# A change to a kernel

A Trainium2 kernel in raw Bass. Each change is traced through the code before it is run; then its result is given, and at the end why.

## The inputs

From the reference program:

~~~python
kernel_name = 'mk_xattn_ffn_d1_seqx_r8_200a4c'
~~~

The reference program's inputs, by name, type and shape:

~~~text
x: float32 [4, 256, 128]
ctx_1024: float32 [4, 256, 128]
L0_ffn_gate_w: float32 [128, 8]
L0_ffn_gate_b: float32 [8]
L0_ffn_w1: float32 [8, 128, 512]
L0_ffn_w3: float32 [8, 128, 512]
L0_ffn_w2: float32 [8, 512, 128]
~~~

## The kernel

This version passes the check below. Parts that the changes do not touch are left out, as marked.

~~~python
from contextlib import ExitStack
import numpy as np
import concourse.bass as bass
from concourse import mybir
P = 128
BATCH, SEQ, D = 4, 256, 128
HEADS, HEAD_DIM = 16, 8
EXPERTS, FFN, TOP_K = 8, 512, 2
EPS = 1e-5
TILES = BATCH * SEQ // P
TPB = SEQ // P
GROUPS = HEADS // 4
ROWS = 32
QK_COLS = 3 * HEAD_DIM
MAX_COL = QK_COLS + 4
VCOLS = HEAD_DIM + 1
VHIGH = 4 * VCOLS
VROWS = 2 * VHIGH
HALF = HEADS // 2
SCORE_COLS = SEQ + P
FT = FFN // P
TOKENS = BATCH * SEQ
CHUNK = 512
CHUNKS = TOKENS // CHUNK
UNITS = 2 * CHUNKS * FT
LAG = 3
def constants():
    def high(a):
        bits = np.ascontiguousarray(a, np.float32).view(np.uint32).astype(np.uint64)
        return ((bits + 0x800) & 0xFFFFF000).astype(np.uint32).view(np.float32)
# ... lines 31 to 44 left out
def build(nc, x, ctx_in, gate_w, gate_b, w1, w3, w2, consts, out, c_dram):
    F32, F32R, BF16 = mybir.dt.float32, mybir.dt.float32r, mybir.dt.bfloat16
    ALU, ACT, AX = mybir.AluOpType, mybir.ActivationFunctionType, mybir.AxisListType
    ds = bass.ds
    with ExitStack() as stack:
        def sb(name, shape, dt=F32):
            return stack.enter_context(nc.sbuf_tensor(name, shape, dt))
        def sem(name):
            return stack.enter_context(nc.semaphore(name))
# ... lines 54 to 65 left out
        w1_sb = sb("w1_sb", [P, EXPERTS * FFN])
        w3_sb = sb("w3_sb", [P, EXPERTS * FFN])
        w2_sb = sb("w2_sb", [P, EXPERTS * FFN])
# ... lines 69 to 90 left out
        x_mid = sb("x_mid", [P, TILES, D])
# ... lines 92 to 103 left out
        wh = [[sb(f"wh{m}_{i}", [P, FFN], F32R) for m in range(3)] for i in range(2)]
        wl = [[sb(f"wl{m}_{i}", [P, FFN], F32R) for m in range(3)] for i in range(2)]
# ... lines 106 to 112 left out
        banks = stack.enter_context(nc.psum_tensor("banks", [P, 8, 512], F32))
        s1 = banks[:, 0:2]
        s2 = [banks[:, 2:4], banks[:, 4:6]]
        pv = banks[:, 6]
        misc = banks[:, 7]
# ... lines 118 to 121 left out
        w_sb = (w1_sb, w3_sb, w2_sb)
        first_s1 = ((s1, banks[:, 5:7]), (banks[:, 2:4], s1), (banks[:, 5:7], s1))
        by_scores = s1[:, :, SCORE_COLS:SCORE_COLS + VROWS]
        in_misc = misc[:, 0:TPB * VROWS].rearrange("p (t c) -> p t c", t=TPB)
        def diagonal(bank):
            return bank.rearrange("p (a b) -> p a b", b=SEQ)[:, :, 0:P]
        const_in = sem("const_in")
        first_in = sem("first_in")
        k_loaded = sem("k_loaded")
        v_loaded = sem("v_loaded")
        rest_in = sem("rest_in")
        gate_in = sem("gate_in")
        w_in = sem("w_in")
        comb_out = sem("comb_out")
        comb_in = [sem(f"comb_in{i}") for i in range(2)]
        out_sem = sem("out_sem")
        dve_chain = sem("dve_chain")
        pool_chain = sem("pool_chain")
        masks_ready = sem("masks_ready")
# ... lines 141 to 152 left out
        q_max_ready = sem("q_max_ready")
        s2_done = [sem(f"s2_done{i}") for i in range(2)]
        exp_done = [sem(f"exp_done{i}") for i in range(2)]
        low_done = [sem(f"low_done{i}") for i in range(2)]
        pv_done = [sem(f"pv_done{i}") for i in range(2)]
        pv_kept = sem("pv_kept")
        pv_turned = [sem(f"pv_turned{i}") for i in range(2)]
        attn_done = [sem(f"attn_done{i}") for i in range(2)]
        x_norm_ready = sem("x_norm_ready")
        x_turned = sem("x_turned")
        xh_ready = sem("xh_ready")
        xl_ready = sem("xl_ready")
        gate_ready = sem("gate_ready")
        logits_done = sem("logits_done")
# ... lines 167 to 171 left out
        w_first_high = sem("w_first_high")
        w_first = sem("w_first")
        w_high = sem("w_high")
# ... lines 175 to 182 left out
        summed = [sem(f"summed{i}") for i in range(2)]
        y_turned = sem("y_turned")
        y_ready = sem("y_ready")
        def after(n):
            return n + 1
        block = stack.enter_context(nc.Block())
        X_PIECES = ((0, 4), (4, 6), (6, 8))
        LAST = BATCH - 1
        PAIRS = EXPERTS // 2
        @block.sync
        def _(sp):
            tiled = lambda a: a.rearrange("(n p) d -> p n d", p=P)
            sp.dma_start(x_in[:, 0:TPB], tiled(x)[:, 0:TPB]).then_inc(first_in, 16)
            sp.dma_start(k_in[:], tiled(ctx_in)[:, 0:TPB]).then_inc(k_loaded, 16)
            sp.dma_start(v_in[:], tiled(ctx_in)[:, 0:TPB]).then_inc(v_loaded, 16)
            sp.dma_start(x_in[:, TPB:], tiled(x)[:, TPB:]).then_inc(rest_in, 16)
            sp.dma_start(gate_sb[:], gate_w).then_inc(gate_in, 16)
            sp.dma_start(bias_sb[:], gate_b.partition_broadcast(P)).then_inc(gate_in, 16)
            for w_sb_, w in ((w1_sb, w1), (w3_sb, w3)):
                sp.dma_start(w_sb_[:].rearrange("p (e f) -> p e f", e=EXPERTS),
                             w.rearrange("e d f -> d e f")).then_inc(w_in, 16)
            sp.dma_start(w2_sb[:].rearrange("p (n d) -> p n d", d=D),
                         w2.rearrange("(n p) d -> p n d", p=P)).then_inc(w_in, 16)
            with sp.Fori(1, BATCH) as b:
                sp.wait_ge(k_nat_ready, b)
                sp.dma_start(k_in[:], tiled(ctx_in)[:, ds(TPB * b, TPB)]).then_inc(k_loaded, 16)
                sp.wait_ge(v_ready[0], b)
                sp.wait_ge(v_ready[1], b)
                sp.dma_start(v_in[:], tiled(ctx_in)[:, ds(TPB * b, TPB)]).then_inc(v_loaded, 16)
            sp.wait_ge(comb_turned, 1)
            for q in range(P // 32):
                sp.dma_start(c_dram[:, 32 * q:32 * q + 32].rearrange("(c i) j -> i c j", i=32),
                             comb_t[32 * q:32 * q + 32, :].rearrange("i (c j) -> i c j", j=32))\
                    .then_inc(comb_out, 16)
            sp.wait_ge(comb_out, 16 * (P // 32))
            rows = c_dram.rearrange("(e n) t -> e (n t)", e=EXPERTS)
            def load_comb(i, e):
                sp.dma_start(comb_all[i][:], rows[ds(e, 1), :].rearrange("a t -> (a t)")
                             .partition_broadcast(P)).then_inc(comb_in[i], 16)
# ... lines 222 to 236 left out
        def _(pe):
            for s in (*pv_done, *pv_turned, up_done, *down_done):
                pe.sem_inc(s, 1)
            def stack_group(g, bank):
                for nat, at in ((q_nat, 0), (k_nat, SEQ)):
                    for t in range(TPB):
                        src = nat[:, t * HEADS + 4 * g:t * HEADS + 4 * g + 4, :]
                        last = nc.tensor.transpose(bank[:, at + t * P:at + (t + 1) * P],
                                                   src.rearrange("p h r -> p (h r)"), ident)
                last.then_inc(stacked, 1)
            def masked(banks_, mask):
                for j in range(2):
                    nc.tensor.matmul(diagonal(banks_[:, j]), cb[:, 0, :],
                                     mask.unsqueeze(1).broadcast_to([P, 2, P]),
                                     start=True, stop=False, skip_group_check=True)
            def rows_of(half, j):
                return slice(ROWS * (2 * half + j), ROWS * (2 * half + j + 1))
            def scores_for_maxima(g, half, s1=s1):
                masked(s1, cb[:, 1, :])
                for j in range(2):
                    q, k = qk_t[rows_of(half, j), g, 0, :], qk_t[rows_of(half, j), g, 1, :]
                    nc.tensor.matmul(s1[:, j, P:P + SEQ], q[:, P:SEQ], k[:, 0:SEQ],
                                     start=False, stop=False, skip_group_check=True)
                for j in range(2):
                    q, k = qk_t[rows_of(half, j), g, 0, :], qk_t[rows_of(half, j), g, 1, :]
                    last = nc.tensor.matmul(s1[:, j, 0:P], q[:, 0:P], k[:, 0:P],
                                            start=False, stop=True, skip_group_check=True)
                last.then_inc(s1_done[half], 1)
            def scores_for_exp(g, half):
                masked(s2[half], cb[:, 2, :])
                for j in range(2):
                    q, k = q_max_t[rows_of(half, j), g, :], qk_t[rows_of(half, j), g, 1, :]
                    nc.tensor.matmul(s2[half][:, j, 0:SEQ], k[:, 0:P], q[:, 0:SEQ],
                                     start=False, stop=False, skip_group_check=True)
                for j in range(2):
                    q, k = q_max_t[rows_of(half, j), g, :], qk_t[rows_of(half, j), g, 1, :]
                    last = nc.tensor.matmul(s2[half][:, j, SEQ:SEQ + P], k[:, P:SEQ], q[:, P:SEQ],
                                            start=False, stop=True, skip_group_check=True)
                last.then_inc(s2_done[half], 1)
# ... lines 276 to 290 left out
            def turn_max():
                for t in range(TPB):
                    last = nc.tensor.transpose(misc[:, t * P:(t + 1) * P],
                                               max_nat[:, t].rearrange("p h r -> p (h r)"), ident)
                last.then_inc(max_turned, 1)
            def turn_values(grp, to):
                for t in range(TPB):
                    for i in range(2):
                        last = nc.tensor.matmul(to[:, t, i * VHIGH:(i + 1) * VHIGH],
                                                o_t[:, 2 * grp + i, t * P:(t + 1) * P], fold,
                                                start=True, stop=True)
                last.then_inc(pv_turned[grp], 1)
            def turn_x(tiles):
                for i, t in enumerate(tiles):
                    last = nc.tensor.transpose(misc[:, i * P:(i + 1) * P], x_norm[:, t, :], ident)
                last.then_inc(x_turned, 1)
# ... lines 307 to 332 left out
            pe.wait_ge(max_done[0], 3)
            pe.wait_ge(stack_kept, GROUPS)
            scores_for_exp(0, 1)
            def sequence(b, last_one):
                for g in range(GROUPS):
                    n = 4 * b + g
                    more = [not last_one or g + ahead < GROUPS for ahead in range(4)]
                    if more[1]:
                        pe.wait_ge(q_max_ready, n + 2)
                        pe.wait_ge(exp_done[0], after(n + 1))
                        scores_for_exp((g + 1) % GROUPS, 0)
                    if more[3]:
                        pe.wait_ge(max_done[1], n + 3)
                        if g == 0:
                            pe.wait_ge(attn_done[1], after(b))
                        pe.wait_ge(stack_kept, n + 4)
                        scores_for_maxima((g + 3) % GROUPS, 0)
                    pe.wait_ge(pv_kept, after(n))
                    if not last_one and g == 2:
                        turn_values(0, by_scores)
                    if last_one and g == 2:
                        pe.wait_ge(xl_ready, 1)
                        turn_values(0, in_misc)
                    if last_one and g == 3:
                        pe.wait_ge(exp_done[0], after(n + 1))
                        pe.wait_ge(w_first, 2)
                        up(0, 0, 0)
                    if g % 2 == 0:
                        pe.wait_ge(v_ready[g // 2], b + 1)
                    pe.wait_ge(low_done[0], n + 1)
                    values(g, 0)
                    if more[2]:
                        pe.wait_ge(max_split, n + 3)
                        pe.wait_ge(stack_kept, GROUPS * BATCH if last_one else n + 4)
                        turn_max()
                    if more[1]:
                        pe.wait_ge(exp_done[1], after(n + 1))
                        scores_for_exp((g + 1) % GROUPS, 1)
                    pe.wait_ge(low_done[1], n + 1)
                    values(g, 1)
                    if more[3]:
                        pe.wait_ge(max_done[0], n + 4)
                        if g == 2:
                            pe.wait_ge(attn_done[0], after(b + 1))
                        scores_for_maxima((g + 3) % GROUPS, 1)
                        if g == GROUPS - 1:
                            pe.wait_ge(pv_kept, after(n + 1))
                            turn_values(1, by_scores)
                    if not last_one:
                        if g == 0:
                            pe.wait_ge(q_nat_ready, b + 2)
                            pe.wait_ge(k_nat_ready, b + 2)
                        pe.wait_ge(q_max_ready, n + 3)
                        stack_group(g, misc)
                    if last_one and g == 1:
                        pe.wait_ge(q_max_ready, n + 3)
                        pe.wait_ge(x_norm_ready, 1)
                        turn_x(range(4))
                    if last_one and g == 2:
                        pe.wait_ge(attn_done[0], after(b + 1))
                        pe.wait_ge(x_norm_ready, 2)
                        turn_x(range(4, 6))
                    if last_one and g == 3:
                        up(1, 0, 0)
                        pe.wait_ge(xl_ready, 2)
                        pe.wait_ge(pv_kept, after(n + 1))
                        turn_values(1, in_misc)
            def gate(tiles):
                for t in tiles:
                    o = misc[:, SEQ + t * EXPERTS:SEQ + (t + 1) * EXPERTS]
                    at = slice(t * P, (t + 1) * P)
                    nc.tensor.matmul(o, xh[:, at], gate_hl[:, 0, :], start=True, stop=False)
                    nc.tensor.matmul(o, xh[:, at], gate_hl[:, 1, :], start=False, stop=False)
                    last = nc.tensor.matmul(o, xl[:, at], gate_hl[:, 0, :], start=False, stop=True)
                return last
            def up(k, base, pair):
                i, c, j = k // (CHUNKS * FT) % 2, k // FT % CHUNKS, k % FT
                n = k % UNITS
                turn = base + k // 2
                if c == 0 and j == 0 and k:
                    pe.wait_ge(w_split[i], after(3 * (pair + k // UNITS - 1 + i) + 1))
                xs = slice(c * CHUNK, (c + 1) * CHUNK)
                js = slice(j * P, (j + 1) * P)
                for m, ps in ((0, g_ps[n % 2]), (1, u_ps[n % 2])):
                    if m == 0:
                        pe.wait_ge(silu_done[n % 2], after(turn))
                    else:
                        if c == 0 and j == 0 and k:
                            pe.wait_ge(w_split[i], after(3 * (pair + k // UNITS - 1 + i) + 2))
                        pe.wait_ge(mul_done[n % 2], after(turn))
                    nc.tensor.matmul(ps, wh[i][m][:, js], xh[:, xs], start=True, stop=False)
                    nc.tensor.matmul(ps, wh[i][m][:, js], xl[:, xs], start=False, stop=False)
                    last = nc.tensor.matmul(ps, wl[i][m][:, js], xh[:, xs], start=False, stop=True)
                last.then_inc(up_done, 1)
            def down(k, pair):
# ... lines 428 to 436 left out
                nc.tensor.matmul(d_ps[c], wh[i][2][:, js], l, start=False, stop=False)
                nc.tensor.matmul(d_ps[c], wl[i][2][:, js], h, start=False,
                                 stop=j == FT - 1).then_inc(down_done[k % 4], 1)
            with pe.Fori(0, LAST) as b:
                sequence(b, False)
            sequence(LAST, True)
            up(2, 0, 0)
            pe.wait_ge(attn_done[1], after(BATCH))
            pe.wait_ge(gate_ready, 1)
            gate(range(6))
            pe.wait_ge(x_norm_ready, 3)
            turn_x(range(6, 8))
            pe.wait_ge(xl_ready, 3)
            gate(range(6, 8)).then_inc(logits_done, 1)
            pe.wait_ge(w_first, 3)
            with pe.Fori(0, PAIRS - 1) as pair:
                for k in range(UNITS):
                    up(k + LAG, UNITS // 2 * pair, pair)
                    down(k, pair)
            pair = PAIRS - 1
# ... lines 457 to 460 left out
            for c in range(CHUNKS):
                pe.wait_ge(summed[c], after(EXPERTS))
                for t in range(CHUNK // P):
                    last = nc.tensor.transpose(banks[:, 6 + c, t * P:(t + 1) * P],
# ... lines 465 to 467 left out
        def _(act):
            for s in (*exp_done, pv_kept, *silu_done):
                act.sem_inc(s, 1)
            act.dma_start(cf[:], consts).then_inc(const_in, 16)
            act.wait_ge(k_loaded, 16)
            k_src = k_in[:].rearrange("p n (h c) -> p (n h) c", c=HEAD_DIM)
            nc.scalar.activation(k_rows[:, :, 2, :].bitcast(F32R), k_src, ACT.Copy)
            nc.scalar.activation(k_rows[:, :, 0, :].bitcast(F32R), k_src, ACT.Copy)
            act.wait_ge(const_in, 16)
            nc.scalar.activation(k_nat[:, :, QK_COLS:ROWS], k_const, ACT.Copy)\
                .then_inc(k_high, 1)
            def keep_stack(g, bank, count):
                act.wait_ge(stacked, count)
                nc.scalar.activation(qk_t[:, g].rearrange("p a t -> p (a t)"), bank,
                                     ACT.Copy).then_inc(stack_kept, 1)
            def exponentials(g, half, n):
                act.wait_ge(s2_done[half], n + 1)
                if not (isinstance(n, int) and n == 0):
                    act.wait_ge(low_done[half], n)
                    act.wait_ge(pv_done[half], after(n - 1))
                src = s2[half][:, :, 0:SCORE_COLS]
                nc.scalar.activation(probs[half][:], src, ACT.Exp)
                nc.scalar.activation(p_high[g % 2][half][:], src, ACT.Exp)\
                    .then_inc(exp_done[half], 1)
            for g, bank in enumerate((misc, banks[:, 2], banks[:, 3], banks[:, 4])):
                keep_stack(g, bank, g + 1)
            for half in range(2):
                exponentials(0, half, 0)
            def keep_sums(g, b, n):
                act.wait_ge(pv_done[1], after(n + 1))
                act.wait_ge(pv_turned[g // 2], after(b))
                nc.scalar.activation(o_t[:, g, :], pv[0:VROWS, 0:SEQ], ACT.Copy)\
                    .then_inc(pv_kept, 1)
            def sequence(b, last_one):
                for g in range(GROUPS):
                    n = 4 * b + g
                    if last_one and g == GROUPS - 1:
                        silu_unit(0, 0)
                        keep_sums(g, b, n)
                        silu_unit(1, 0)
                    elif g == GROUPS - 1:
                        exponentials(g + 1, 0, n + 1)
                        keep_sums(g, b, n)
                        exponentials(g + 1, 1, n + 1)
                    else:
                        exponentials(g + 1, 0, n + 1)
                        exponentials(g + 1, 1, n + 1)
                        keep_sums(g, b, n)
                    if last_one and g < 3:
                        act.wait_ge(w_in, 48)
                        nc.scalar.activation(wh[0][g][:], w_sb[g][:, 0:FFN], ACT.Copy)\
                            .then_inc(w_first_high, 1)
                    if not last_one:
                        keep_stack(g, misc, n + GROUPS + 1)
                    if last_one and g in (1, 2):
                        keep_x(g - 1)
            def keep_x(piece):
                act.wait_ge(x_turned, piece + 1)
                lo, hi = X_PIECES[piece]
                nc.scalar.activation(xh[:, lo * P:hi * P], misc[:, 0:(hi - lo) * P],
                                     ACT.Copy).then_inc(xh_ready, 1)
            def silu_unit(k, pair):
                act.wait_ge(up_done, after(UNITS * pair + k + 1))
                act.wait_ge(mul_done[k % 2], after(UNITS // 2 * pair + k // 2))
                nc.scalar.activation(silu[k % 2][:], g_ps[k % 2], ACT.Silu)\
                    .then_inc(silu_done[k % 2], 1)
            def high_unit(k, pair):
                act.wait_ge(mul_done[k % 2], after(UNITS // 2 * pair + k // 2 + 1))
                act.wait_ge(down_done[k % 4], after(UNITS // 4 * pair + k // 4))
                nc.scalar.activation(hh[k % 4][:], hid[k % 2][:], ACT.Copy)\
                    .then_inc(hh_done[k % 4], 1)
            with act.Fori(0, LAST) as b:
                sequence(b, False)
            sequence(LAST, True)
            high_unit(0, 0)
            keep_x(2)
            act.wait_ge(shifted, 1)
            nc.scalar.activation(prob[:], logits[:], ACT.Exp).then_inc(gate_exp, 1)
            with act.Fori(0, PAIRS - 1) as pair:
                for k in range(UNITS):
                    silu_unit(k + 2, pair)
                    high_unit(k + 1, pair)
# ... lines 550 to 556 left out
        def _(pool):
# ... lines 558 to 560 left out
            def link(ins, base=0):
                pool_steps[0] += 1
                ins.then_inc(pool_chain, 1)
                pool.wait_ge(pool_chain, base + pool_steps[0])
            def none(n):
                return zeros[:, 0:n * HEAD_DIM].rearrange("p (n c) -> p n c", c=HEAD_DIM)
            k_src = k_in[:].rearrange("p n (h c) -> p (n h) c", c=HEAD_DIM)
            def low_keys():
                nc.gpsimd.tensor_tensor(k_rows[:, :, 1, :].bitcast(F32R), k_src,
                                        k_rows[:, :, 0, :], ALU.subtract).then_inc(k_nat_ready, 1)
            def keys(b, base):
                pool.wait_ge(k_loaded, 16 * b + 16)
                nc.gpsimd.tensor_tensor(k_rows[:, :, 2, :].bitcast(F32R), k_src,
                                        none(TPB * HEADS), ALU.add)
                link(nc.gpsimd.tensor_tensor(k_rows[:, :, 0, :].bitcast(F32R), k_src,
                                             none(TPB * HEADS), ALU.add), base)
                low_keys()
            def parts(t, grp, low):
                first = (t * HEADS + grp * HALF) * VROWS + (VHIGH if low else 0)
                flat = v_pad[:, first:first + 4 * (VROWS + VCOLS)]\
                    .rearrange("p (h c) -> p h c", c=VROWS + VCOLS)[:, :, 0:VCOLS]
                flat2 = v_pad[:, first + 4 * VROWS:first + 4 * VROWS + 4 * (VROWS + VCOLS)]\
                    .rearrange("p (h c) -> p h c", c=VROWS + VCOLS)[:, :, 0:VCOLS]
                return flat, flat2
            def value_columns(b, grp, base):
                pool.wait_ge(v_loaded, 16 * b + 16)
                for low in (False, True):
                    for t in range(TPB):
                        for i, dst in enumerate(parts(t, grp, low)):
                            at = (2 * grp + i) * 4 * HEAD_DIM
                            src = v_in[:, t, at:at + 4 * HEAD_DIM]\
                                .rearrange("p (h c) -> p h c", c=HEAD_DIM)
                            if low:
                                last = nc.gpsimd.tensor_tensor(
                                    dst[:, :, 0:HEAD_DIM], src,
                                    parts(t, grp, False)[i][:, :, 0:HEAD_DIM].bitcast(F32),
                                    ALU.subtract)
                            else:
                                last = nc.gpsimd.tensor_tensor(dst[:, :, 0:HEAD_DIM], src,
                                                               none(4), ALU.add)
                    if not low:
                        link(last, base)
                last.then_inc(v_ready[grp], 1)
            def low_probs(g, n):
                pool.wait_ge(exp_done[0], after(n + 1))
                nc.gpsimd.tensor_tensor(p_low[g % 2][0][:], probs[0][:],
                                        p_high[g % 2][0][:].bitcast(F32), ALU.subtract)\
                    .then_inc(low_done[0], 1)
            def inverse_root(tiles, count):
                pool.wait_ge(var_ready, count)
                nc.gpsimd.tensor_tensor(rstd[:, tiles], veps[:, tiles], power[:, tiles], ALU.pow)\
                    .then_inc(rstd_ready, 1)
            nc.gpsimd.memset(power[:], -0.5)
            link(nc.gpsimd.memset(zeros[:], 0.0))
            nc.gpsimd.memset(v_pad[:].bitcast(F32), 0.0).then_inc(pool_chain, 1)
            pool_steps[0] += 1
            inverse_root(slice(0, TPB), 1)
            pool.wait_ge(k_high, 1)
            low_keys()
            pool.wait_ge(pool_chain, 2)
            for t in range(TPB):
                for grp in range(2):
                    for dst in parts(t, grp, False):
                        nc.gpsimd.memset(dst[:, :, HEAD_DIM:VCOLS].bitcast(F32), 1.0)
            value_columns(0, 0, 0)
            low_probs(0, 0)
            value_columns(0, 1, 0)
            inverse_root(slice(TPB, TILES), 2)
            nc.gpsimd.memset(acc[:], 0.0)
            def sequence(b, last_one, base):
                for g in range(GROUPS):
                    n = 4 * b + g
                    if not last_one and g == 0:
                        pool.wait_ge(stacked, n + GROUPS)
                        keys(b + 1, base)
                    if not (last_one and g == GROUPS - 1):
                        low_probs(g + 1, n + 1)
                    if not last_one and g % 2:
                        pool.wait_ge(pv_done[1], after(n + 1))
                        value_columns(b + 1, g // 2, base)
                    if last_one and g == 0:
                        inverse_root(slice(0, TPB * LAST), 3)
                    if last_one and g < 3:
                        pool.wait_ge(w_first_high, g + 1)
                        nc.gpsimd.tensor_tensor(wl[0][g][:], w_sb[g][:, 0:FFN],
                                                wh[0][g][:].bitcast(F32), ALU.subtract)\
                            .then_inc(w_first, 1)
            before = pool_steps[0]
            with pool.Fori(0, LAST) as b:
                pool_steps[0] = before
                sequence(b, False, 3 * b)
            assert pool_steps[0] == before + 3
            sequence(LAST, True, 0)
            inverse_root(slice(TPB * LAST, TILES), 4)
            def low_unit(k, pair):
                pool.wait_ge(hh_done[k % 4], UNITS // 4 * pair + k // 4 + 1)
                pool.wait_ge(down_done[k % 4], after(UNITS // 4 * pair + k // 4))
                nc.gpsimd.tensor_tensor(hl[k % 4][:], hid[k % 2][:], hh[k % 4][:].bitcast(F32),
                                        ALU.subtract).then_inc(hl_done[k % 4], 1)
            def add_chunk(c, count):
                pool.wait_ge(scaled[c], after(count))
                pool.wait_ge(summed[c], after(count - 1))
                nc.gpsimd.tensor_tensor(acc[:, c, :], acc[:, c, :], part[c][:], ALU.add)\
                    .then_inc(summed[c], 1)
            def experts(pair, last_one):
                for k in range(UNITS):
                    if not (last_one and k + LAG + 2 >= UNITS):
                        low_unit(k + LAG + 2, pair)
                    if k % FT == FT - 1:
                        add_chunk(k // FT % CHUNKS, 2 * pair + k // (FT * CHUNKS) + 1)
# ... lines 671 to 676 left out
        def _(dve):
# ... lines 678 to 680 left out
            def link(ins, base=0):
                steps[0] += 1
                ins.then_inc(dve_chain, 1)
                dve.wait_ge(dve_chain, base + steps[0])
# ... lines 685 to 687 left out
            def moments(src, tiles, scale, base):
                for t in tiles:
                    last = nc.vector.bn_stats(bn[:, t, :], src[:, t, :])
                link(last, base)
                for t in tiles:
                    last = nc.vector.bn_aggr(stats[:, 2 * t:2 * t + 2], bn[:, t, :])
                link(last, base)
                at = slice(tiles[0], tiles[-1] + 1)
                nc.vector.tensor_scalar(veps[:, at], var[:, at], EPS, scale, ALU.add, ALU.mult)\
                    .then_inc(var_ready, 1)
# ... lines 698 to 705 left out
            def queries(b_next, base):
                for t in range(TPB):
                    at = TPB * b_next + t
                    last = nc.vector.tensor_scalar(
                        q_norm[:, t, :], x_in[:, ds(at, 1), :].rearrange("p a d -> p (a d)"),
                        stats[:, ds(2 * at, 1)], rstd[:, ds(at, 1)],
                        ALU.subtract, ALU.mult)
                link(last, base)
                src = q_norm[:].rearrange("p n (h c) -> p (n h) c", c=HEAD_DIM)
                rows = q_nat[:, :, 0:QK_COLS].rearrange("p n (r c) -> p n r c", c=HEAD_DIM)
                link(nc.vector.tensor_copy(
                    rows[:, :, 0:2, :].bitcast(F32R),
                    src.unsqueeze(2).broadcast_to([P, TPB * HEADS, 2, HEAD_DIM])), base)
                nc.vector.tensor_tensor(rows[:, :, 2, :].bitcast(F32R), src, rows[:, :, 0, :],
                                        ALU.subtract).then_inc(q_nat_ready, 1)
            def maxima(half, count, s1=s1):
                if half == 0 and not (isinstance(count, int) and count == 1):
                    dve.wait_ge(max_split, count - 1)
                dve.wait_ge(s1_done[half], count)
                hs = slice(2 * half, 2 * half + 2)
                nc.vector.tensor_reduce(neg_max[:, 0, hs], s1[:, :, 0:P], AX.X, ALU.max,
                                        negate=True)
                return nc.vector.tensor_reduce(neg_max[:, 1, hs], s1[:, :, P:P + SEQ], AX.X,
                                               ALU.max, negate=True).then_inc(max_done[half], 1)
            def split_maxima(base, count):
                if not (isinstance(count, int) and count == 1):
                    dve.wait_ge(max_turned, count - 1)
                dve.wait_ge(max_done[0], count)
                dve.wait_ge(max_done[1], count)
                link(nc.vector.tensor_copy(max_nat[:, :, :, MAX_COL].bitcast(F32R), neg_max[:]),
                     base)
                nc.vector.tensor_tensor(max_nat[:, :, :, MAX_COL + 1].bitcast(F32R), neg_max[:],
                                        max_nat[:, :, :, MAX_COL], ALU.subtract)\
                    .then_inc(max_split, 1)
            def place_maxima(g, count):
                dve.wait_ge(max_turned, count)
                dve.wait_ge(stack_kept, count)
                nc.vector.tensor_tensor(q_max_t[:, g, :], misc[:, 0:SEQ],
                                        qk_t[:, g, 0, :].bitcast(F32), ALU.add)\
                    .then_inc(q_max_ready, 1)
            def finish_heads(b, grp, base, turned):
                dve.wait_ge(pv_turned[grp], after(b + 1))
                o = turned.rearrange("p t (h c) -> p t h c", c=VCOLS)
                link(nc.vector.reciprocal(r_den[:], o[:, :, :, HEAD_DIM]), base)
                nc.vector.tensor_tensor(
                    attn[:], o[:, :, :, 0:HEAD_DIM],
                    r_den[:].unsqueeze(3).broadcast_to([P, TPB, HALF, HEAD_DIM]), ALU.mult)\
                    .then_inc(attn_done[grp], 1)
            def add_residual(b, grp):
                dve.wait_ge(attn_done[grp], after(b + 1))
                cols = slice(grp * HALF * HEAD_DIM, (grp + 1) * HALF * HEAD_DIM)
                return nc.vector.tensor_tensor(
                    x_mid[:, ds(TPB * b, TPB), cols], attn[:].rearrange("p t h c -> p t (h c)"),
                    x_in[:, ds(TPB * b, TPB), cols], ALU.add)
            def low_probs(g, n):
                dve.wait_ge(exp_done[1], after(n + 1))
                nc.vector.tensor_tensor(p_low[g % 2][1][:], probs[1][:],
                                        p_high[g % 2][1][:].bitcast(F32), ALU.subtract)\
                    .then_inc(low_done[1], 1)
# ... lines 765 to 774 left out
            def x_mid_normalised(tiles, count):
                dve.wait_ge(rstd_ready, count)
                for t in tiles:
                    last = nc.vector.tensor_scalar(x_norm[:, t, :], x_mid[:, t, :],
                                                   stats[:, 2 * t:2 * t + 1], rstd[:, t:t + 1],
                                                   ALU.subtract, ALU.mult)
                    if t in (3, 5, 7):
                        last.then_inc(x_norm_ready, 1)
            def low_x(piece):
                dve.wait_ge(xh_ready, piece + 1)
                lo, hi = X_PIECES[piece]
                nc.vector.tensor_tensor(xl[:, lo * P:hi * P], misc[:, 0:(hi - lo) * P],
                                        xh[:, lo * P:hi * P].bitcast(F32),
                                        ALU.subtract).then_inc(xl_ready, 1)
            def keep_logits():
                dve.wait_ge(logits_done, 1)
                nc.vector.tensor_tensor(
                    logits[:],
                    misc[:, SEQ:SEQ + TILES * EXPERTS].rearrange("p (t e) -> p t e", e=EXPERTS),
                    bias_sb[:].unsqueeze(1).broadcast_to([P, TILES, EXPERTS]), ALU.add)\
                    .then_inc(logits_kept, 1)
            def sequence(b, last_one, per):
                base = per * b
                for g in range(GROUPS):
                    n = 4 * b + g
                    more = [not last_one or g + ahead < GROUPS for ahead in range(4)]
                    low_probs(g, n)
                    if last_one and g == 2:
                        low_x(0)
                    if last_one and g == 3:
                        low_x(1)
                        multiply(0, 0)
                    if more[3]:
                        if not last_one and g == 2:
                            dve.wait_ge(pv_turned[0], after(b + 1))
                        maxima(0, n + 4)
                    if more[2]:
                        place_maxima((g + 2) % GROUPS, n + 3)
                    if not last_one and g == 0:
                        dve.wait_ge(stacked, 4 * b + GROUPS)
                        queries(b + 1, base)
                    if g >= 2:
                        finish_heads(b, g - 2, base, in_misc if last_one else by_scores)
                    if more[3]:
                        maxima(1, n + 4)
                        split_maxima(base, n + 4)
                    if g >= 2:
                        last = add_residual(b, g - 2)
                    if last_one and g == 0:
                        moments(x_mid, range(TPB * LAST), 1.0, base)
                    if last_one and g == 1:
                        x_mid_normalised(range(TPB * LAST), 3)
                        dve.wait_ge(gate_in, 32)
                        link(nc.vector.tensor_copy(gate_hl[:, 0, :], gate_sb[:]), base)
                        nc.vector.tensor_tensor(gate_hl[:, 1, :], gate_sb[:],
                                                gate_hl[:, 0, :].bitcast(F32),
                                                ALU.subtract).then_inc(gate_ready, 1)
                return last
            def multiply(k, pair):
                dve.wait_ge(silu_done[k % 2], after(UNITS // 2 * pair + k // 2 + 1))
                dve.wait_ge(hl_done[(k - 2) % 4],
                            after(UNITS // 4 * pair + (k - 2) // 4 + 1))
                nc.vector.tensor_tensor(hid[k % 2][:], silu[k % 2][:], u_ps[k % 2], ALU.mult)\
                    .then_inc(mul_done[k % 2], 1)
            before = steps[0]
            PER = 8
            with dve.Fori(0, LAST) as b:
                steps[0] = before
                sequence(b, False, PER)
            assert steps[0] - before == PER, steps[0] - before
            steps[0] = before
            base = PER * LAST
            link(sequence(LAST, True, PER), base)
            moments(x_mid, range(TPB * LAST, TILES), 1.0, base)
            multiply(1, 0)
            x_mid_normalised(range(TPB * LAST, TILES), 4)
            low_x(2)
            keep_logits()
            dve.wait_ge(logits_kept, 1)
            def split_weights(i, m, e, count):
                src = w_sb[m][:, ds(e * FFN, FFN)]
                ins = nc.vector.tensor_copy(wh[i][m][:], src)
                ins.then_inc(w_high, 1)
                dve.wait_ge(w_high, count)
                nc.vector.tensor_tensor(wl[i][m][:], src, wh[i][m][:].bitcast(F32),
                                        ALU.subtract).then_inc(w_split[i], 1)
            link(nc.vector.tensor_reduce(row[:], logits[:], AX.X, ALU.max), base)
            nc.vector.tensor_tensor(logits[:], logits[:],
                                    row[:].unsqueeze(2).broadcast_to([P, TILES, EXPERTS]),
                                    ALU.subtract).then_inc(shifted, 1)
            multiply(2, 0)
            dve.wait_ge(gate_exp, 1)
# ... lines 867 to 885 left out
            def scale(k, pair):
                i, c = k // (CHUNKS * FT), k // FT % CHUNKS
                dve.wait_ge(down_done[k % 4], after(UNITS // 4 * pair + k // 4 + 1))
                dve.wait_ge(comb_in[i], 16 * (pair + 1))
                dve.wait_ge(summed[c], after(2 * pair + i))
                nc.vector.tensor_tensor(part[c][:], d_ps[c],
                                        comb_all[i][:, c * CHUNK:(c + 1) * CHUNK], ALU.mult)\
                    .then_inc(scaled[c], 1)
            def experts(pair, last_one):
                count = 6 * pair
                for k in range(UNITS):
                    if k < 2:
                        dve.wait_ge(up_done, after(UNITS * pair))
                        split_weights(1, k, 2 * pair + 1, count + k + 1)
                    if k == 2:
                        dve.wait_ge(down_done[3], after(UNITS // 4 * pair))
                        split_weights(1, k, 2 * pair + 1, count + k + 1)
                    if not last_one and k in (6, 7):
                        dve.wait_ge(up_done, after(UNITS * pair + UNITS // 2))
                        split_weights(0, k - 6, 2 * pair + 2, count + k - 6 + 4)
                    if not last_one and k == 8:
                        dve.wait_ge(down_done[3], after(UNITS // 4 * pair + UNITS // 8))
                        split_weights(0, k - 6, 2 * pair + 2, count + k - 6 + 4)
                    if not (last_one and k + LAG + 1 >= UNITS):
                        multiply(k + LAG + 1, pair)
                    if k % FT == FT - 1:
                        scale(k, pair)
            for k in range(3, LAG + 1):
                multiply(k, 0)
            with dve.Fori(0, PAIRS - 1) as pair:
                experts(pair, False)
            experts(PAIRS - 1, True)
            half = TILES // 2
            for c in range(CHUNKS):
                dve.wait_ge(y_turned, c + 1)
                nc.vector.tensor_tensor(
# ... lines 922 to 925 left out
_INS = ["x", "ctx_1024", "L0_ffn_gate_w", "L0_ffn_gate_b", "L0_ffn_w1", "L0_ffn_w3", "L0_ffn_w2"]
def kernel(**inputs):
# ... lines 928 to 935 left out
    args = [nc.dram_tensor(name, a.shape, mybir.dt.from_np(a.dtype), kind="ExternalInput").ap()
            for name, a in arrays.items()]
    out = nc.dram_tensor("out", (TOKENS, D), mybir.dt.float32, kind="ExternalOutput").ap()
    c_dram = nc.dram_tensor("c_dram", (EXPERTS * TILES, P), mybir.dt.float32, kind="Internal").ap()
# ... lines 940 to 943 left out
~~~

## The check

Each version is built for the chip and then run in the instruction-level simulator with its race detector on. The run must end, and the outputs must be finite and agree with the reference within bounds. A version can fail by a data race, a semaphore race, a deadlock, NaN or inf, wrong values, a read of memory that it has not written, or a refusal by the build. The simulator fills memory that was never written with NaN and refuses most reads of bytes that still belong to an earlier tile.

## Change 1, to the kernel above

~~~diff
--- before.py
+++ after.py
@@ -131,6 +131,7 @@
         v_loaded = sem("v_loaded")
         rest_in = sem("rest_in")
         gate_in = sem("gate_in")
+        w_first_in = sem("w_first_in")
         w_in = sem("w_in")
         comb_out = sem("comb_out")
         comb_in = [sem(f"comb_in{i}") for i in range(2)]
@@ -186,7 +187,7 @@
         def after(n):
             return n + 1
         block = stack.enter_context(nc.Block())
-        X_PIECES = ((0, 4), (4, 6), (6, 8))
+        X_PIECES = ((0, 4), (4, 8))
         LAST = BATCH - 1
         PAIRS = EXPERTS // 2
         @block.sync
@@ -198,11 +199,13 @@
             sp.dma_start(x_in[:, TPB:], tiled(x)[:, TPB:]).then_inc(rest_in, 16)
             sp.dma_start(gate_sb[:], gate_w).then_inc(gate_in, 16)
             sp.dma_start(bias_sb[:], gate_b.partition_broadcast(P)).then_inc(gate_in, 16)
-            for w_sb_, w in ((w1_sb, w1), (w3_sb, w3)):
-                sp.dma_start(w_sb_[:].rearrange("p (e f) -> p e f", e=EXPERTS),
-                             w.rearrange("e d f -> d e f")).then_inc(w_in, 16)
-            sp.dma_start(w2_sb[:].rearrange("p (n d) -> p n d", d=D),
-                         w2.rearrange("(n p) d -> p n d", p=P)).then_inc(w_in, 16)
+            for experts, signal in ((slice(0, 1), w_first_in), (slice(1, EXPERTS), w_in)):
+                for w_sb_, w in ((w1_sb, w1), (w3_sb, w3)):
+                    sp.dma_start(w_sb_[:].rearrange("p (e f) -> p e f", e=EXPERTS)[:, experts],
+                                 w.rearrange("e d f -> d e f")[:, experts]).then_inc(signal, 16)
+                tiles = slice(experts.start * FT, experts.stop * FT)
+                sp.dma_start(w2_sb[:].rearrange("p (n d) -> p n d", d=D)[:, tiles],
+                             w2.rearrange("(n p) d -> p n d", p=P)[:, tiles]).then_inc(signal, 16)
             with sp.Fori(1, BATCH) as b:
                 sp.wait_ge(k_nat_ready, b)
                 sp.dma_start(k_in[:], tiled(ctx_in)[:, ds(TPB * b, TPB)]).then_inc(k_loaded, 16)
@@ -351,12 +354,8 @@
                     if not last_one and g == 2:
                         turn_values(0, by_scores)
                     if last_one and g == 2:
-                        pe.wait_ge(xl_ready, 1)
+                        pe.wait_ge(q_max_ready, GROUPS * BATCH)
                         turn_values(0, in_misc)
-                    if last_one and g == 3:
-                        pe.wait_ge(exp_done[0], after(n + 1))
-                        pe.wait_ge(w_first, 2)
-                        up(0, 0, 0)
                     if g % 2 == 0:
                         pe.wait_ge(v_ready[g // 2], b + 1)
                     pe.wait_ge(low_done[0], n + 1)
@@ -384,22 +383,13 @@
                             pe.wait_ge(k_nat_ready, b + 2)
                         pe.wait_ge(q_max_ready, n + 3)
                         stack_group(g, misc)
-                    if last_one and g == 1:
-                        pe.wait_ge(q_max_ready, n + 3)
+                    if last_one and g == 2:
+                        pe.wait_ge(attn_done[0], after(b + 1))
                         pe.wait_ge(x_norm_ready, 1)
                         turn_x(range(4))
-                    if last_one and g == 2:
-                        pe.wait_ge(attn_done[0], after(b + 1))
-                        pe.wait_ge(x_norm_ready, 2)
-                        turn_x(range(4, 6))
-                    if last_one and g == 3:
-                        up(1, 0, 0)
-                        pe.wait_ge(xl_ready, 2)
-                        pe.wait_ge(pv_kept, after(n + 1))
-                        turn_values(1, in_misc)
             def gate(tiles):
                 for t in tiles:
-                    o = misc[:, SEQ + t * EXPERTS:SEQ + (t + 1) * EXPERTS]
+                    o = pv[:, t * EXPERTS:(t + 1) * EXPERTS]
                     at = slice(t * P, (t + 1) * P)
                     nc.tensor.matmul(o, xh[:, at], gate_hl[:, 0, :], start=True, stop=False)
                     nc.tensor.matmul(o, xh[:, at], gate_hl[:, 1, :], start=False, stop=False)
@@ -440,14 +430,21 @@
             with pe.Fori(0, LAST) as b:
                 sequence(b, False)
             sequence(LAST, True)
+            pe.wait_ge(w_first, 2)
+            pe.wait_ge(xl_ready, 1)
+            pe.wait_ge(exp_done[0], after(GROUPS * BATCH))
+            up(0, 0, 0)
+            pe.wait_ge(pv_kept, after(GROUPS * BATCH))
+            turn_values(1, in_misc)
+            up(1, 0, 0)
+            pe.wait_ge(gate_ready, 1)
+            gate(range(4))
             up(2, 0, 0)
             pe.wait_ge(attn_done[1], after(BATCH))
-            pe.wait_ge(gate_ready, 1)
-            gate(range(6))
-            pe.wait_ge(x_norm_ready, 3)
-            turn_x(range(6, 8))
-            pe.wait_ge(xl_ready, 3)
-            gate(range(6, 8)).then_inc(logits_done, 1)
+            pe.wait_ge(x_norm_ready, 2)
+            turn_x(range(4, 8))
+            pe.wait_ge(xl_ready, 2)
+            gate(range(4, 8)).then_inc(logits_done, 1)
             pe.wait_ge(w_first, 3)
             with pe.Fori(0, PAIRS - 1) as pair:
                 for k in range(UNITS):
@@ -491,6 +488,10 @@
                     .then_inc(exp_done[half], 1)
             for g, bank in enumerate((misc, banks[:, 2], banks[:, 3], banks[:, 4])):
                 keep_stack(g, bank, g + 1)
+            act.wait_ge(w_first_in, 48)
+            for m in range(3):
+                nc.scalar.activation(wh[0][m][:], w_sb[m][:, 0:FFN], ACT.Copy)\
+                    .then_inc(w_first_high, 1)
             for half in range(2):
                 exponentials(0, half, 0)
             def keep_sums(g, b, n):
@@ -502,9 +503,7 @@
                 for g in range(GROUPS):
                     n = 4 * b + g
                     if last_one and g == GROUPS - 1:
-                        silu_unit(0, 0)
                         keep_sums(g, b, n)
-                        silu_unit(1, 0)
                     elif g == GROUPS - 1:
                         exponentials(g + 1, 0, n + 1)
                         keep_sums(g, b, n)
@@ -513,14 +512,10 @@
                         exponentials(g + 1, 0, n + 1)
                         exponentials(g + 1, 1, n + 1)
                         keep_sums(g, b, n)
-                    if last_one and g < 3:
-                        act.wait_ge(w_in, 48)
-                        nc.scalar.activation(wh[0][g][:], w_sb[g][:, 0:FFN], ACT.Copy)\
-                            .then_inc(w_first_high, 1)
                     if not last_one:
                         keep_stack(g, misc, n + GROUPS + 1)
-                    if last_one and g in (1, 2):
-                        keep_x(g - 1)
+                    if last_one and g == 2:
+                        keep_x(0)
             def keep_x(piece):
                 act.wait_ge(x_turned, piece + 1)
                 lo, hi = X_PIECES[piece]
@@ -539,8 +534,10 @@
             with act.Fori(0, LAST) as b:
                 sequence(b, False)
             sequence(LAST, True)
+            silu_unit(0, 0)
+            silu_unit(1, 0)
             high_unit(0, 0)
-            keep_x(2)
+            keep_x(1)
             act.wait_ge(shifted, 1)
             nc.scalar.activation(prob[:], logits[:], ACT.Exp).then_inc(gate_exp, 1)
             with act.Fori(0, PAIRS - 1) as pair:
@@ -623,6 +620,10 @@
                     for dst in parts(t, grp, False):
                         nc.gpsimd.memset(dst[:, :, HEAD_DIM:VCOLS].bitcast(F32), 1.0)
             value_columns(0, 0, 0)
+            for m in range(3):
+                pool.wait_ge(w_first_high, m + 1)
+                nc.gpsimd.tensor_tensor(wl[0][m][:], w_sb[m][:, 0:FFN],
+                                        wh[0][m][:].bitcast(F32), ALU.subtract).then_inc(w_first, 1)
             low_probs(0, 0)
             value_columns(0, 1, 0)
             inverse_root(slice(TPB, TILES), 2)
@@ -640,11 +641,6 @@
                         value_columns(b + 1, g // 2, base)
                     if last_one and g == 0:
                         inverse_root(slice(0, TPB * LAST), 3)
-                    if last_one and g < 3:
-                        pool.wait_ge(w_first_high, g + 1)
-                        nc.gpsimd.tensor_tensor(wl[0][g][:], w_sb[g][:, 0:FFN],
-                                                wh[0][g][:].bitcast(F32), ALU.subtract)\
-                            .then_inc(w_first, 1)
             before = pool_steps[0]
             with pool.Fori(0, LAST) as b:
                 pool_steps[0] = before
@@ -778,7 +774,7 @@
                     last = nc.vector.tensor_scalar(x_norm[:, t, :], x_mid[:, t, :],
                                                    stats[:, 2 * t:2 * t + 1], rstd[:, t:t + 1],
                                                    ALU.subtract, ALU.mult)
-                    if t in (3, 5, 7):
+                    if t in (3, 7):
                         last.then_inc(x_norm_ready, 1)
             def low_x(piece):
                 dve.wait_ge(xh_ready, piece + 1)
@@ -790,7 +786,7 @@
                 dve.wait_ge(logits_done, 1)
                 nc.vector.tensor_tensor(
                     logits[:],
-                    misc[:, SEQ:SEQ + TILES * EXPERTS].rearrange("p (t e) -> p t e", e=EXPERTS),
+                    pv[:, 0:TILES * EXPERTS].rearrange("p (t e) -> p t e", e=EXPERTS),
                     bias_sb[:].unsqueeze(1).broadcast_to([P, TILES, EXPERTS]), ALU.add)\
                     .then_inc(logits_kept, 1)
             def sequence(b, last_one, per):
@@ -799,11 +795,8 @@
                     n = 4 * b + g
                     more = [not last_one or g + ahead < GROUPS for ahead in range(4)]
                     low_probs(g, n)
-                    if last_one and g == 2:
+                    if last_one and g == 3:
                         low_x(0)
-                    if last_one and g == 3:
-                        low_x(1)
-                        multiply(0, 0)
                     if more[3]:
                         if not last_one and g == 2:
                             dve.wait_ge(pv_turned[0], after(b + 1))
@@ -815,13 +808,14 @@
                         queries(b + 1, base)
                     if g >= 2:
                         finish_heads(b, g - 2, base, in_misc if last_one else by_scores)
+                    if last_one and g == 0:
+                        dve.wait_ge(q_max_ready, n + 3)
+                        moments(x_mid, range(TPB * LAST), 1.0, base)
                     if more[3]:
                         maxima(1, n + 4)
                         split_maxima(base, n + 4)
                     if g >= 2:
                         last = add_residual(b, g - 2)
-                    if last_one and g == 0:
-                        moments(x_mid, range(TPB * LAST), 1.0, base)
                     if last_one and g == 1:
                         x_mid_normalised(range(TPB * LAST), 3)
                         dve.wait_ge(gate_in, 32)
@@ -846,9 +840,10 @@
             base = PER * LAST
             link(sequence(LAST, True, PER), base)
             moments(x_mid, range(TPB * LAST, TILES), 1.0, base)
+            multiply(0, 0)
+            x_mid_normalised(range(TPB * LAST, TILES), 4)
             multiply(1, 0)
-            x_mid_normalised(range(TPB * LAST, TILES), 4)
-            low_x(2)
+            low_x(1)
             keep_logits()
             dve.wait_ge(logits_kept, 1)
             def split_weights(i, m, e, count):
@@ -912,6 +907,7 @@
                         scale(k, pair)
             for k in range(3, LAG + 1):
                 multiply(k, 0)
+            dve.wait_ge(w_in, 48)
             with dve.Fori(0, PAIRS - 1) as pair:
                 experts(pair, False)
             experts(PAIRS - 1, True)
~~~

### Trace

1. Hunks in order.
 - New semaphore `w_first_in`.
 - `X_PIECES` becomes two pieces.
 - SP loads expert 0 on `w_first_in` and experts 1 to 7 on `w_in`.
 - PE `sequence`: the wait before `turn_values(0, in_misc)` changes. `up(0)`, `up(1)` and `turn_values(1, in_misc)` leave, and `turn_x(range(4))` moves to g=2.
 - `gate` writes `pv` (bank 6) instead of `misc` (bank 7).
 - PE tail reordered.
 - ACT makes `wh[0]` at the start; `keep_x` and `silu_unit` move.
 - Pool makes `wl[0]` at the start.
 - DVE: `x_norm_ready` at t=3 and 7, `low_x(0)` at g=3, `moments` earlier behind a `q_max_ready` wait, `multiply(0)` and `multiply(1)` moved, logits read from `pv`, and a wait on `w_in` 48 before the loop.

2. Weights: is every byte loaded before its reader? w2 has 8·512/128 = 32 row tiles. `tiles` is 0:4 for expert 0 and 4:32 for the rest, so together they cover the buffer. `act.wait_ge(w_first_in, 48)` is the full sum of three DMAs, which the Trainium skill gives as the point where all data has landed. Pool reads `w_sb` after `w_first_high` m+1, behind that wait. `split_weights` starts with expert 1, after `dve.wait_ge(w_in, 48)`. All three are covered.

3. Can the new startup waits block? The SP DMAs for expert 0 are issued before any SP wait. ACT needs only those. Pool needs three ACT copies, which precede `exponentials`. Pool's earlier `low_keys` and `inverse_root` feed the stacks ACT keeps, and they come before the new loop. No cycle forms.

4. `moments` at last g=0, n=12: it reads `x_mid` tiles 0 to 5, whose last writer is `add_residual(2,1)` on DVE. The Trainium skill warns that DVE order alone does not protect a read after write. Formerly the link in `split_maxima` stood between. Now `dve.wait_ge(q_max_ready, n + 3)` waits for 15, and the fifteenth increment is `place_maxima(2, 15)`, a DVE instruction issued after `add_residual`. DVE is strict FIFO, so that completion covers the write. The chain count is assigned as links are emitted, so swapping with `split_maxima` keeps it consistent.

5. `misc` in the last sequence. At g=2 PE waits for `q_max_ready` 16, the last `place_maxima` read, before `turn_values(0, in_misc)` writes columns 0:144. DVE `finish_heads(3,0)` reads them and raises `attn_done[0]`. PE waits for `after(4)` = 5 before `turn_x(range(4))`. ACT `keep_x(0)` and DVE `low_x(0)` read next, ordered by `xh_ready`. PE waits for `xl_ready` 1 before `turn_values(1, in_misc)`, and for `attn_done[1]` 5 before `turn_x(range(4, 8))`. Every overwrite of bank 7 there has its wait.

6. Liveness of the tail.
 - ACT g=2: `keep_sums` gives `pv_kept` 16, then `keep_x(0)` waits for `x_turned` 1. PE reaches `turn_x` after DVE's g=2, which needs nothing from `keep_x`.
 - DVE g=3: `low_probs(3,15)` precedes `low_x(0)`, so `values(3,1)` gets its `low_done[1]` 16.
 - PE then passes `w_first` 2, `xl_ready` 1, `exp_done[0]` 17 (1+16), does `up(0)`, and passes `pv_kept` 17 from ACT g=3.
 - DVE `finish_heads(3,1)` follows, then `moments`, `multiply(0)` after `silu_unit(0)`, `x_mid_normalised` (`x_norm_ready` 2), and `multiply(1)` after `up(1)` and `silu_unit(1)`.
 - PE `up(2)` needs `mul_done[0]` 2, already given; `turn_x` and `keep_x(1)` follow, then `low_x(1)` and `gate(range(4, 8))`. No deadlock appears.

7. Do the `up` units see complete x? k=0 to 3 read columns 0:512, covered by `xl_ready` 1. k=4 starts chunk 1, after `xl_ready` 2. This is complete.

8. Bank 6 before the gate: the last `pv` reader is `keep_sums(3)`. PE passed `pv_kept` 17 before `gate(range(4))`, so the writes are safe. The `start=True` matmuls clear only status bits, so the earlier logits columns survive, and no two groups are open at once.

9. Bank 6 after the gate: what keeps PE from overwriting the logits before `keep_logits` reads `pv[:, 0:64]`? PE after `logits_done`: `pe.wait_ge(w_first, 3)`, long met, then `up(3,0,0)` and `down(0,0)`. `up(3)` waits for `silu_done[1]` and `mul_done[1]` at `after(1)` = 2. `multiply(1, 0)` stands before `low_x(1)` and `keep_logits()`, so the wait proves nothing about the logits read. `down(0)` consumes `hh[0]` and `hl[0]`, products of `high_unit(0)` and Pool `low_unit(0)`, which depend on `multiply(0)`. That too precedes `keep_logits`. No printed PE wait names `logits_kept` or `shifted`.

10. Which bank is `d_ps[0]`? Its definition and the head of `down` are left out. The old code ran `up(0)` and `up(1)` before `keep_sums(3)` had been waited for, so `g_ps` and `u_ps` cannot sit in bank 6. The closing transposes use `banks[:, 6 + c]` behind `summed[c]`, which is what draining `d_ps[c]` would require; that points to `d_ps` in banks 6 and 7, though banks 0 and 1 are not excluded. With banks 6 and 7 the old logits in bank 7 met their first overwrite only at `down(4)`, whose input comes from `multiply(4)`, after `keep_logits`. Moving them to bank 6 exposes them to `down(0)`.

11. Under that layout the DVE read and the PE write of bank 6 have no ordering semaphore between them. In time, `up(3)`'s six 512-column matmuls would usually let the read finish first, so values could still be right; a detector that follows semaphores objects regardless.

12. Weighing: weights, `misc`, `x_mid` and liveness close on printed waits. The one open place is the DVE logits read of bank 6 against `down(0)`, resting on an inferred bank for `d_ps[0]`. The forecast is a data race on PSUM bank 6. Should `d_ps` lie elsewhere, a pass is expected, with `moments` as the riskiest access, closed by the `q_max_ready` wait.

Verdict before the run: it fails with a data race (chance of passing: 42 in 100).

### Result

The version passed the check.

## Why change 1 passed

A near version failed with a data race:

~~~text
RaceCondition: Single-core race (core 0)
READ(w2_sb) without proper synchronization with prior op WRITE(w2_sb) that updates w_in to 48, but this READ only waited on w_in >= 32.
Prior Instruction I-63 :  SP DMACopy out=[dt.float32@w2_sb_set+512:[[4096, 128], [128, 28], [1, 128]]] in=[dt.float32@in_L0_ffn_w2_set+65536:[[512, 32], [16384, 28], [1, 512]]] queue=qSPDynamicHW mode=Copy oob_is_err=True cce_op=AluOpType.bypass single_packet=False dst_dge_shape=(262144, 4, 512, 28, 1048576, 32, 0, 1) ant_dge_precooked=False  update:S[w_in]+=16
[cut]
~~~

From that version to this one:

~~~diff
--- before.py
+++ after.py
@@ -908,4 +908,5 @@
             for k in range(3, LAG + 1):
                 multiply(k, 0)
+            dve.wait_ge(w_in, 48)
             with dve.Fori(0, PAIRS - 1) as pair:
                 experts(pair, False)
~~~

The easiest break was the load split. The SP now brings experts 1 to 7 in three DMAs that raise `w_in` to 48, and the change deletes the ACT wait `act.wait_ge(w_in, 48)`. In the old kernel that wait stood in the last sequence before `silu_unit(0, 0)`; `multiply` waits on `silu_done`, so DVE inherited it before the expert loop. The new early wait, `act.wait_ge(w_first_in, 48)`, vouches for expert 0 only.

DVE reads the rest in `split_weights`, from `w_sb[m][:, ds(e * FFN, FFN)]`, first with e = 1. The added `dve.wait_ge(w_in, 48)` comes before both `experts` calls.

The near version lacks only that line. I-63 writes `w2_sb` from element 512, 28 row tiles, and takes `w_in` to 48; the READ had "only waited on w_in >= 32". The printed part of the message does not name the reader, and no printed line waits for `w_in` 32; likely the reader is `split_weights(1, k, 2 * pair + 1, count + k + 1)` at k = 2.

The rule is the message's: a reader must be ordered after the last write, as by a wait of its own, or of an engine that signals it, for the value that the write brings. The Trainium skill's DMA page agrees that only the full increment means all data has landed, and that one DMA's increments may fill another's count.

On a chip. No chip run of this version is shown, and a pass in the simulator leaves that open.

The trace in hindsight. Step 10 went wrong, and steps 11 and 12 rest on it; the waits that step 9 lists are as printed. It took the closing transposes into `banks[:, 6 + c]` behind `pe.wait_ge(summed[c], after(EXPERTS))` as a sign that `d_ps` lies in banks 6 and 7. But `add_chunk` writes `acc[:, c, :]` and increments `summed[c]`, so that wait also says that the sum is complete, whichever bank held the products. The trace admitted banks 0 and 1, then forecast on the other guess. The printed `exp_done[0]` wait before `up(0, 0, 0)` suggests that the up products use `s2[0]`'s banks 2 and 3; where `d_ps` lies stays open, since neither its definition nor the head of `down`, which could hold a further wait, is printed. An unproved bank should not have outweighed the waits that closed.

Step 2 reached the line that matters, but did not ask what had ordered these DVE reads before ACT's wait was removed.

To carry over. When a load is split over two semaphores and an old wait is removed, list every engine that was ordered through that wait, and check that each later reader is now ordered after the full count of the semaphore that covers its bytes, by its own wait or through an engine that waited for it.
